# Gated convolution: the low-half split of the key products moves from the vector engine to a scalar-engine negation plus an accumulating GpSimd DMA, with its semaphores renamed and rewired

A Trainium2 kernel in raw Bass, reviewed for correctness before it was run.

## The reference

~~~python
import numpy as np
import jax
import jax.numpy as jnp
def _softmax(x, axis=-1):
    return jax.nn.softmax(x, axis=axis)
def _gelu(x):
    return jax.nn.gelu(x, approximate=True)
def _silu(x):
    return jax.nn.silu(x)
def _sigmoid(x):
    return jax.nn.sigmoid(x)
def _layernorm(x, axis=-1, eps=1e-05):
    m = jnp.mean(x, axis=axis, keepdims=True)
    v = jnp.var(x, axis=axis, keepdims=True)
    return (x - m) / jnp.sqrt(v + eps)
def _scatter_add(tgt, idx, src, axis=0):
    return tgt.at[idx].add(src)
def _segment_sum(src, seg, n):
    return jax.ops.segment_sum(src, seg, n)
kernel_name = 'mk_flamingo_gated_d1_seqx_r2_573eb0'
def setup_inputs(seed: int=0):
    np.random.seed(seed)
    _w = jnp.asarray
    def _rec_inputs():
        import jax
        import jax.numpy as jnp
        _rk = jax.random.key(seed)
        x = 0.0003765 + 1 * jax.random.normal(jax.random.fold_in(_rk, 1), (16, 512, 1024), jnp.float32)
        _lenS = 512 - jax.random.randint(jax.random.fold_in(_rk, 7), (16,), 0, max(1, 512 // 4) + 1, jnp.int32)
        _lenS2 = 512 - jax.random.randint(jax.random.fold_in(_rk, 8), (16,), 0, max(1, 512 // 4) + 1, jnp.int32)
        _ctx_2048P = jax.random.normal(jax.random.fold_in(_rk, 11), (16, 16, 1024), jnp.float32)
        _ctx_2048c = jax.random.dirichlet(jax.random.fold_in(_rk, 511), 0.3 * jnp.ones((16,), jnp.float32), (16, 512))
        _ctx_2048t = jnp.einsum('bsk,bkd->bsd', _ctx_2048c, _ctx_2048P)
        _ctx_2048t = _ctx_2048t * jax.lax.rsqrt(jnp.mean(jnp.square(_ctx_2048t)) + 1e-12) * 0.953939
        ctx_2048 = -0.000292821 + 1.00034 * (_ctx_2048t + 0.3 * jax.random.normal(jax.random.fold_in(_rk, 611), (16, 512, 1024), jnp.float32))
        _g = jax.random.normal(jax.random.fold_in(_rk, 9001), (2, 1), jnp.float32)
        _g = jnp.sign(_g) * jnp.maximum(jnp.abs(_g), 1.0) + (_g == 0) * 1.0
        g_xattn = _g[0]
        g_ffn = _g[1]
        return (x, ctx_2048, g_xattn, g_ffn)
    x, ctx_2048, g_xattn, g_ffn = _rec_inputs()
    def _L0_xattn_setup():
        import jax, jax.numpy as jnp
        import numpy as np
        key = jax.random.key(seed)
        k1, k2, k3, k4, k5 = jax.random.split(key, 5)
        B, D_MODEL, L = (2, 512, 1024)
        HEAD_DIM = 8
        H = D_MODEL // HEAD_DIM
        return {'k': jax.random.normal(k1, (B, D_MODEL, L), dtype=jnp.float32), 'v': jax.random.normal(k2, (B, D_MODEL, L), dtype=jnp.float32), 'q': jax.random.normal(k3, (B, D_MODEL, L), dtype=jnp.float32), 'ssm_kernel': jax.random.normal(k4, (H, L), dtype=jnp.float32), 'D': jax.random.normal(k5, (H,), dtype=jnp.float32), 'head_dim': HEAD_DIM}
    _L0_xattn_all = _L0_xattn_setup()
    _L0_xattn_in = {k: v for k, v in _L0_xattn_all.items() if k in ('ssm_kernel', 'D')}
    del _L0_xattn_all
    def _L0_ffn_setup():
        import jax, jax.numpy as jnp
        import numpy as np
        TOP_K = 2
        CAPACITY_FACTOR = 1.0
        def _ffn(x, w1, w2):
            h = x @ w1
            x1, x2 = jnp.split(h, 2, axis=-1)
            return x1 * jax.nn.silu(x2) @ w2
        key = jax.random.key(seed)
        ks = jax.random.split(key, 6)
        B, S, D, F, E_r, E_s = (4, 1024, 1024, 512, 7, 1)
        sc_in = 1.0 / np.sqrt(D)
        sc_mid = 1.0 / np.sqrt(F)
        return {'x': jax.random.normal(ks[0], (B, S, D), dtype=jnp.float32), 'gate_w': jax.random.normal(ks[1], (D, E_r), dtype=jnp.float32) * sc_in, 'expert_bias': jnp.zeros((E_r,), dtype=jnp.float32), 'shared_w1': jax.random.normal(ks[2], (E_s, D, 2 * F), dtype=jnp.float32) * sc_in, 'shared_w2': jax.random.normal(ks[3], (E_s, F, D), dtype=jnp.float32) * sc_mid, 'routed_w1': jax.random.normal(ks[4], (E_r, D, 2 * F), dtype=jnp.float32) * sc_in, 'routed_w2': jax.random.normal(ks[5], (E_r, F, D), dtype=jnp.float32) * sc_mid}
    _L0_ffn_all = _L0_ffn_setup()
    _L0_ffn_in = {k: v for k, v in _L0_ffn_all.items() if k in ('gate_w', 'expert_bias', 'shared_w1', 'shared_w2', 'routed_w1', 'routed_w2')}
    del _L0_ffn_all
    return {'x': x, 'ctx_2048': ctx_2048, 'g_xattn': g_xattn, 'g_ffn': g_ffn, 'L0_xattn_ssm_kernel': _L0_xattn_in['ssm_kernel'], 'L0_xattn_D': _L0_xattn_in['D'], 'L0_ffn_gate_w': _L0_ffn_in['gate_w'], 'L0_ffn_expert_bias': _L0_ffn_in['expert_bias'], 'L0_ffn_shared_w1': _L0_ffn_in['shared_w1'], 'L0_ffn_shared_w2': _L0_ffn_in['shared_w2'], 'L0_ffn_routed_w1': _L0_ffn_in['routed_w1'], 'L0_ffn_routed_w2': _L0_ffn_in['routed_w2']}
def reference(x, ctx_2048, g_xattn, g_ffn, L0_xattn_ssm_kernel, L0_xattn_D, L0_ffn_gate_w, L0_ffn_expert_bias, L0_ffn_shared_w1, L0_ffn_shared_w2, L0_ffn_routed_w1, L0_ffn_routed_w2):
    import jax
    import jax.numpy as jnp
    def _L0_xattn_ref(k, v, q, ssm_kernel, D, head_dim):
        import jax, jax.numpy as jnp
        import numpy as np
        B, HD, L = k.shape
        H = HD // head_dim
        fft_size = 2 * L
        k_ = k.reshape(B, H, head_dim, L)
        v_ = v.reshape(B, H, head_dim, L)
        q_ = q.reshape(B, H, head_dim, L)
        kv = jnp.einsum('bhil,bhjl->bijhl', k_, v_)
        kv_f = jnp.fft.rfft(kv, n=fft_size)
        kernel_f = jnp.fft.rfft(ssm_kernel, n=fft_size)
        y = jnp.fft.irfft(kv_f * kernel_f, n=fft_size)[..., :L]
        out = y + kv * D[None, None, None, :, None]
        out = jnp.einsum('bijhl,bhil->bjhl', out, q_)
        out = jnp.transpose(out, (0, 2, 1, 3)).reshape(B, H * head_dim, L)
        return out.astype(k.dtype)
    def _L0_ffn_ref(x, gate_w, expert_bias, shared_w1, shared_w2, routed_w1, routed_w2):
        import jax, jax.numpy as jnp
        import numpy as np
        TOP_K = 2
        CAPACITY_FACTOR = 1.0
        def _ffn(x, w1, w2):
            h = x @ w1
            x1, x2 = jnp.split(h, 2, axis=-1)
            return x1 * jax.nn.silu(x2) @ w2
        B, S, D = x.shape
        E_r = gate_w.shape[1]
        T = B * S
        capacity = max(1, int(CAPACITY_FACTOR * T / E_r))
        flat_x = x.reshape(T, D)
        shared_sum = jax.vmap(_ffn, in_axes=(None, 0, 0))(flat_x, shared_w1, shared_w2).sum(0)
        gate_logits = flat_x @ gate_w + expert_bias
        aff = jax.nn.sigmoid(gate_logits)
        _, topk_idx = jax.lax.top_k(aff, TOP_K)
        mask = (topk_idx[:, :, None] == jnp.arange(E_r)[None, None, :]).any(axis=1)
        score = jnp.where(mask, aff, -1.0).T
        _, sel_idx = jax.lax.top_k(score, capacity)
        kept = jnp.take_along_axis(mask.T, sel_idx, axis=1)
        w = jnp.where(kept, jnp.take_along_axis(aff.T, sel_idx, axis=1), 0.0)
        inp = flat_x[sel_idx]
        out = jax.vmap(_ffn)(inp, routed_w1, routed_w2)
        routed_sum = jnp.zeros_like(flat_x).at[sel_idx].add(out * w[:, :, None])
        return (shared_sum + routed_sum).reshape(B, S, D)
    x = x + jnp.tanh(g_xattn[0]) * _L0_xattn_ref(ctx_2048, ctx_2048, _layernorm(x, axis=-1), L0_xattn_ssm_kernel, L0_xattn_D, 8)
    x = x + jnp.tanh(g_ffn[0]) * _L0_ffn_ref(_layernorm(x, axis=-1), L0_ffn_gate_w, L0_ffn_expert_bias, L0_ffn_shared_w1, L0_ffn_shared_w2, L0_ffn_routed_w1, L0_ffn_routed_w2)
    return x
_drawn_inputs = setup_inputs
def setup_inputs(seed=0):
    import zlib
    import numpy as np
    out = dict(_drawn_inputs(seed))
    spreads = {'L0_ffn_expert_bias': (0.0, 0.8)}
    factors = {'L0_ffn_gate_w': 7.734,
     'L0_ffn_shared_w1': 5.918,
     'L0_ffn_shared_w2': 5.914,
     'L0_ffn_routed_w1': 7.207,
     'L0_ffn_routed_w2': 7.21}
    for name, (base, spread) in spreads.items():
        noise = np.random.default_rng([zlib.crc32(name.encode()), seed]).standard_normal(out[name].shape)
        drawn = base * np.exp(spread * noise) if base else spread * noise
        out[name] = jnp.asarray(drawn.astype(out[name].dtype))
    for name, factor in factors.items():
        out[name] = (out[name] * factor).astype(out[name].dtype)
    return out
~~~

## The kernel before

This version passed the check below.

Parts that the change does not touch are left out, as marked.

~~~python
import math
import numpy as np
import concourse.bass as bass
from concourse import mybir
from contextlib import ExitStack
F32 = mybir.dt.float32
F32R = mybir.dt.float32r
I32 = mybir.dt.int32
ALU = mybir.AluOpType
ACT = mybir.ActivationFunctionType
AX = mybir.AxisListType
P = 128
BANK = 512
HD = 8
PAIRS = HD * (HD + 1) // 2
EPS = 1e-5
LN = slice(0, 2)
PAD = 1152
class Pool:
    def __init__(self, nc, ctx, tag):
        self.nc, self.ctx, self.tag = nc, ctx, tag
    def sb(self, name, shape, dt=F32):
        return self.ctx.enter_context(self.nc.sbuf_tensor(f"{self.tag}_{name}", shape, dt))
    def ps(self, name, shape, dt=F32):
        return self.ctx.enter_context(self.nc.psum_tensor(f"{self.tag}_{name}", shape, dt))
    def sem(self, name):
        return self.ctx.enter_context(self.nc.semaphore(f"{self.tag}_{name}"))
def identity_steps(nc, pool, ident, made):
    nc.gpsimd.memset(ident[:, :], 0.0).then_inc(made, 1)
    pool.wait_ge(made, 1)
    nc.gpsimd.affine_select(out=ident[:, :], in_=ident[:, :], compare_op=ALU.not_equal, fill=1.0,
                            base=0, pattern=[[-1, P]], channel_multiplier=1).then_inc(made, 1)
def prepare_filters(nc, ssm_kernel, D, filt_hi, filt_lo, z_d, out):
    H, L = ssm_kernel.shape
    T = z_d.shape[0] - P
    with ExitStack() as ctx:
# ... lines 37 to 58 left out
        def _(dve):
            nc.vector.memset(full[:, :], 0.0).then_inc(cleared, 1)
            nc.vector.memset(zero[:, :], 0.0).then_inc(zeroed, 1)
            dve.wait_ge(loaded, 32)
            nc.vector.tensor_tensor(full[:, P - 1:P], full[:, P - 1:P], d[:, :], ALU.add).then_inc(tapped, 1)
            dve.wait_ge(tapped, 1)
            nc.vector.tensor_copy(hi[:, :], full[:, :]).then_inc(rounded, 1)
            dve.wait_ge(rounded, 1)
            nc.vector.tensor_tensor(lo[:, :], full[:, :], hi[:, :].bitcast(F32), ALU.subtract).then_inc(split, 1)
def gated_conv(nc, x, xT, cT, g_xattn, gate_w, expert_bias, filt_hi, filt_lo, z_d, zT_d, logit_d, out):
    B, S, L = x.shape
    H = S // HD
    NT = L // P
    G = NT // 2
    E = gate_w.shape[1]
    NB = B // 2
    D1 = HD // 2 - 1
    RUN = HD * (D1 + 1)
    QX = HD + D1
    M = G * B
    HALF = L // 2
# ... lines 80 to 86 left out
    with ExitStack() as ctx:
# ... lines 88 to 92 left out
        qx = [m.sb(f"qx{u}", [P, NT, B, QX]) for u in range(2)]
        kv = [m.sb(f"kv{s}", [P, G, B, PAIRS]) for s in range(2)]
        kv_hi = [m.sb(f"kv_hi{u}", [P, NT, B, PAIRS], F32R) for u in range(2)]
        kv_lo = [m.sb(f"kv_lo{u}", [P, NT, B, PAIRS], F32R) for u in range(2)]
        tz_hi = [m.sb(f"tz_hi{u}", [P, L], F32R) for u in range(2)]
        tz_lo = [m.sb(f"tz_lo{u}", [P, L], F32R) for u in range(2)]
# ... lines 99 to 113 left out
        mv = [m.sb(f"mv{k}", [P, 2]) for k in range(2)]
        root = [m.sb(f"root{k}", [P, 2]) for k in range(2)]
        psY = [m.ps(f"psY{u}", [P, 2, BANK]) for u in range(2)]
        psQ = m.ps("psQ", [P, BANK])
        psO = m.ps("psO", [P, BANK])
        psZ = m.ps("psZ", [P, BANK])
        psL = m.ps("psL", [P, BANK])
        const = m.sem("const")
        made = m.sem("made")
        gate = m.sem("gate")
        passed = m.sem("passed")
        x_in = [m.sem(f"x_in{u}") for u in range(2)]
        kT_in = m.sem("kT_in")
        tz_in = [m.sem(f"tz_in{u}") for u in range(2)]
        x1_out, z_out, zT_out, l_out = m.sem("x1_out"), m.sem("z_out"), m.sem("zT_out"), m.sem("l_out")
        kx_set = m.sem("kx_set")
        kv_set = m.sem("kv_set")
        sq_set = m.sem("sq_set")
        hi_set, lo_set = m.sem("hi_set"), m.sem("lo_set")
        y_done, y_set = m.sem("y_done"), m.sem("y_set")
        told = [m.sem(f"told{k}") for k in range(2)]
        rooted = [m.sem(f"rooted{k}") for k in range(2)]
        xhat_set = m.sem("xhat_set")
        q_turned, q_set = m.sem("q_turned"), m.sem("q_set")
        multiplied, added = m.sem("multiplied"), m.sem("added")
        o_turned = m.sem("o_turned")
        x1_set = m.sem("x1_set")
        z_set = m.sem("z_set")
        z_turned, zT_set = m.sem("z_turned"), m.sem("zT_set")
        l_done, l_set = m.sem("l_done"), m.sem("l_set")
        ROOT = 3
        block = ctx.enter_context(nc.Block())
        def keys_of(half):
            return slice((1 - half) * G, (2 - half) * G)
        def runs(t, half, offset, *dims):
            a = t[:, half * G:(half + 1) * G]
            return bass.AP(a.tensor, a.offset + offset, [a.ap[0], [QX, M], *dims])
# ... lines 151 to 165 left out
        def _(sp):
# ... lines 167 to 191 left out
            load_keys(1)
            def step(h, u, ahead, back, back2):
                if ahead:
                    load_filter(h + 1, 1 - u)
                if not (isinstance(h, int) and h >= H - 2):
# ... lines 197 to 199 left out
                if back:
                    store_x1(h - 1)
                if ahead:
                    load_x(h + 1, 1 - u)
                if back:
# ... lines 205 to 215 left out
            sp.wait_ge(l_out, 16)
        @block.gpsimd
        def _(pool):
            identity_steps(nc, pool, ident, made)
            nc.gpsimd.memset(eps[:, :], EPS).then_inc(made, 1)
            nc.gpsimd.memset(minus_half[:, :], -0.5).then_inc(made, 1)
            pool.wait_ge(made, 4)
            def roots(k, h):
                def link(ins, n):
                    ins.then_inc(rooted[k], 1)
                    pool.wait_ge(rooted[k], ROOT * h + n)
                pool.wait_ge(told[k], 3 * h + 3)
                wait(pool, xhat_set if k == 0 else z_set, h)
                link(nc.gpsimd.tensor_tensor(root[k][:, 0:1], mv[k][:, 1:2], eps[:, :], ALU.add), 1)
                link(nc.gpsimd.tensor_tensor(root[k][:, 0:1], root[k][:, 0:1], minus_half[:, :], ALU.pow), 2)
                pool.sem_inc(passed, 1)
                link(nc.gpsimd.tensor_scalar(root[k][:, 1:2], mv[k][:, 0:1], root[k][:, 0:1], -1.0,
                                             ALU.mult, ALU.mult), 3)
            roots(0, 0)
            def step(h, u, ahead, back, back2):
                if back:
                    roots(1, h - 1)
                if ahead:
                    roots(0, h + 1)
            steady(pool, step)
            roots(1, H - 1)
        @block.scalar
        def _(act):
            act.wait_ge(const, 48)
            act.wait_ge(made, 2)
            nc.scalar.activation(tg[:, :], g[:, :], ACT.Tanh).then_inc(gate, 1)
            def keys(h):
                act.wait_ge(kT_in, 16 * h + 16)
                wait(act, kv_set, 2 * h)
                nc.scalar.activation(kx[:, :, :, 0:HD].rearrange("p t b i -> p (t b) i"),
                                     kT[:, :, :, :].rearrange("p t b i -> p (t b) i"), ACT.Copy).then_inc(kx_set, 1)
            def keys_on(h):
                nc.scalar.activation(kx[:, :, :, HD:QX].rearrange("p t b i -> p (t b) i"),
                                     kT[:, :, :, 0:D1].rearrange("p t b i -> p (t b) i"), ACT.Copy).then_inc(kx_set, 1)
            def squares(h, half):
                act.wait_ge(kx_set, 2 * h + 2)
                wait(act, lo_set, 2 * (h - 1) + half + 1)
                nc.scalar.activation(kv[half][:, :, :, 0:HD].rearrange("p t b i -> p (t b) i"),
                                     kx[:, keys_of(half), :, 0:HD].rearrange("p t b i -> p (t b) i"),
                                     ACT.Square).then_inc(sq_set, 1)
            def high(h, u, half):
                act.wait_ge(kv_set, 2 * h + half + 1)
                act.wait_ge(sq_set, 2 * h + half + 1)
                wait(act, y_done, NT * (h - 1))
                nc.scalar.activation(kv_hi[u][:, keys_of(half)].rearrange("p t b i -> p (t b i)"),
                                     kv[half][:, :, :, :].rearrange("p t b i -> p (t b i)"), ACT.Copy).then_inc(hi_set, 1)
            def conv_out(h, a):
                act.wait_ge(y_done, NT * h + a + 1)
                if a % G == 0:
                    wait(act, multiplied, 2 * (h - 1) + a // G + 1)
                nc.scalar.activation(y[a // G][:, a % G].rearrange("p (c b) i -> p c (b i)", c=2),
                                     psY[a % 2][:, :, 0:NB * PAIRS], ACT.Copy).then_inc(y_set, 1)
            def normal_x(h, u):
                act.wait_ge(rooted[0], ROOT * h + ROOT)
                wait(act, q_turned, 2 * h)
                nc.scalar.activation(xhat[:, :], xn[u][:, :], ACT.Identity, bias=root[0][:, 1:2],
                                     scale=root[0][:, 0:1]).then_inc(xhat_set, 1)
            def queries(h, u, half):
                act.wait_ge(q_turned, 2 * h + half + 1)
                wait(act, multiplied, 2 * (h - 2) + half + 1)
                rows = qx[u][:, half * G:(half + 1) * G].rearrange("p t b i -> p (t b) i")
                src = psQ[:, :].rearrange("p (m i) -> p m i", i=HD)
                nc.scalar.activation(rows[:, :, 0:HD], src, ACT.Copy).then_inc(q_set, 1)
                nc.scalar.activation(rows[:, :, HD:QX], src[:, :, 0:D1], ACT.Copy).then_inc(q_set, 1)
            def normal_x1(h):
                act.wait_ge(rooted[1], ROOT * h + ROOT)
                wait(act, z_out, 16 * h)
                wait(act, z_turned, 2 * h)
                nc.scalar.activation(z[:, :], x1[:, :], ACT.Identity, bias=root[1][:, 1:2],
                                     scale=root[1][:, 0:1]).then_inc(z_set, 1)
            def columns(h, half):
                act.wait_ge(z_turned, 2 * h + half + 1)
                if half == 0:
                    wait(act, zT_out, 16 * h)
                    wait(act, l_done, h)
                nc.scalar.activation(zT[:, half * G:(half + 1) * G, :].rearrange("p t n -> p (t n)"), psZ[:, :],
                                     ACT.Copy).then_inc(zT_set, 1)
            keys(0)
            keys_on(0)
            squares(0, 0)
            squares(0, 1)
            high(0, 0, 0)
            high(0, 0, 1)
            def step(h, u, ahead, back, back2):
                if back2:
                    columns(h - 2, 1)
                conv_out(h, 0)
                if ahead:
                    keys(h + 1)
                conv_out(h, 1)
                if ahead:
                    keys_on(h + 1)
                normal_x(h, u)
                if ahead:
                    squares(h + 1, 0)
                conv_out(h, 2)
                queries(h, u, 0)
                if ahead:
                    high(h + 1, 1 - u, 0)
                conv_out(h, 3)
                queries(h, u, 1)
                if ahead:
                    squares(h + 1, 1)
                conv_out(h, 4)
                if ahead:
                    high(h + 1, 1 - u, 1)
                conv_out(h, 5)
                if back:
                    normal_x1(h - 1)
                conv_out(h, 6)
                if back:
                    columns(h - 1, 0)
                conv_out(h, 7)
            steady(act, step)
            columns(H - 2, 1)
            normal_x1(H - 1)
            columns(H - 1, 0)
            columns(H - 1, 1)
        @block.vector
        def _(dve):
            def tell(k, h, half, src):
                if half == 0:
                    wait(dve, rooted[k], ROOT * h)
                nc.vector.bn_stats(stats[k][:, half, :], src[:, half * HALF:(half + 1) * HALF]).then_inc(told[k], 1)
            def tell_all(k, h):
                dve.wait_ge(told[k], 3 * h + 2)
                dve.sem_inc(passed, 1)
                nc.vector.bn_aggr(mv[k][:, :], stats[k][:, :, :].rearrange("p a b -> p (a b)")).then_inc(told[k], 1)
            def tell_x(h, u):
                dve.wait_ge(x_in[u], uses(h, u))
                tell(0, h, 0, xn[u])
                tell(0, h, 1, xn[u])
                tell_all(0, h)
            def low(h, u, half):
                dve.wait_ge(hi_set, 2 * h + half + 1)
                nc.vector.tensor_tensor(kv_lo[u][:, keys_of(half)].rearrange("p t b i -> p (t b i)"),
                                        kv[half][:, :, :, :].rearrange("p t b i -> p (t b i)"),
                                        kv_hi[u][:, keys_of(half)].rearrange("p t b i -> p (t b i)").bitcast(F32),
                                        ALU.subtract).then_inc(lo_set, 1)
            def multiply(h, u, half):
                dve.wait_ge(y_set, NT * h + G * (half + 1))
                dve.wait_ge(q_set, 4 * h + 2 * (half + 1))
                wait(dve, added, 3 * (2 * h + half))
                ys = y[half][:, :, :, :].rearrange("p t b i -> p (t b) i")
                near = ys[:, :, 0:RUN].rearrange("p m (d i) -> p m d i", i=HD)
                far = ys[:, :, RUN:PAIRS]
                base = prod[:, :, :]
                def place(first, *dims):
                    return bass.AP(base.tensor, base.offset + first, [base.ap[0], [HD * HD, M], *dims])
                nc.vector.tensor_tensor(place(0, [HD, D1 + 1], [1, HD]), near,
                                        runs(qx[u], half, 0, [1, D1 + 1], [1, HD]), ALU.mult)
                nc.vector.tensor_tensor(place(RUN + 1, [HD + 1, D1], [1, HD]), near[:, :, 1:D1 + 1, :],
                                        runs(qx[u], half, 0, [0, D1], [1, HD]), ALU.mult)
                nc.vector.tensor_tensor(place(RUN, [HD + 1, HD // 2]), far,
                                        runs(qx[u], half, HD // 2, [1, HD // 2]), ALU.mult)
                nc.vector.tensor_tensor(place(HD * HD - HD // 2, [1, HD // 2]), far,
                                        runs(qx[u], half, 0, [1, HD // 2]), ALU.mult).then_inc(multiplied, 1)
            def add_up(h, half):
                n = 3 * (2 * h + half)
                dve.wait_ge(multiplied, 2 * h + half + 1)
                nc.vector.tensor_tensor(prod[:, :, 0:32], prod[:, :, 0:32], prod[:, :, 32:64], ALU.add).then_inc(added, 1)
                dve.wait_ge(added, n + 1)
                nc.vector.tensor_tensor(prod[:, :, 0:16], prod[:, :, 0:16], prod[:, :, 16:32], ALU.add).then_inc(added, 1)
                dve.wait_ge(added, n + 2)
                wait(dve, o_turned, 2 * (h - 1) + half + 1)
                nc.vector.tensor_tensor(oT[half][:, :, :].rearrange("p t (b j) -> p (t b) j", j=HD),
                                        prod[:, :, 0:HD], prod[:, :, HD:2 * HD], ALU.add).then_inc(added, 1)
            def residual(h, u, half):
                cols = slice(half * HALF, (half + 1) * HALF)
                dve.wait_ge(o_turned, 2 * h + half + 1)
                if half == 0:
                    dve.wait_ge(x_in[u], uses(h, u))
                    wait(dve, x1_out, 16 * h)
                    wait(dve, z_set, h)
                nc.vector.scalar_tensor_tensor(out=x1[:, cols], in0=psO[:, :], scalar=tg[:, 0:1], in1=xn[u][:, cols],
                                               op0=ALU.mult, op1=ALU.add).then_inc(x1_set, 1)
                dve.wait_ge(x1_set, 2 * h + half + 1)
                tell(1, h, half, x1)
                if half == 1:
                    tell_all(1, h)
            def logits(h):
                dve.wait_ge(l_done, h + 1)
                nc.vector.tensor_tensor(logit[:, h, :], psL[:, 0:E], bias[:, :], ALU.add).then_inc(l_set, 1)
            def pairs(h, half):
                dve.wait_ge(kx_set, 2 * h + 2)
                wait(dve, lo_set, 2 * (h - 1) + half + 1)
                tiles = keys_of(half).start // G
                dst = kv[half][:, :, :, :].rearrange("p t b i -> p (t b) i")
                nc.vector.tensor_tensor(dst[:, :, HD:RUN].rearrange("p m (d i) -> p m d i", i=HD),
                                        runs(kx, tiles, 0, [0, D1], [1, HD]), runs(kx, tiles, 1, [1, D1], [1, HD]),
                                        ALU.mult)
                nc.vector.tensor_tensor(dst[:, :, RUN:PAIRS], runs(kx, tiles, 0, [1, HD // 2]),
                                        runs(kx, tiles, HD // 2, [1, HD // 2]), ALU.mult).then_inc(kv_set, 1)
            pairs(0, 0)
            pairs(0, 1)
            tell_x(0, 0)
            low(0, 0, 0)
            low(0, 0, 1)
            dve.wait_ge(gate, 1)
            dve.wait_ge(const, 48)
            def step(h, u, ahead, back, back2):
                if back:
                    residual(h - 1, 1 - u, 0)
                    multiply(h - 1, 1 - u, 1)
                if ahead:
                    pairs(h + 1, 0)
                if back:
                    add_up(h - 1, 1)
                if ahead:
                    pairs(h + 1, 1)
                    low(h + 1, 1 - u, 0)
                if back2:
                    logits(h - 2)
                if back:
                    residual(h - 1, 1 - u, 1)
                multiply(h, u, 0)
                add_up(h, 0)
                if ahead:
                    tell_x(h + 1, 1 - u)
                    low(h + 1, 1 - u, 1)
            steady(dve, step)
            residual(H - 1, 1, 0)
            multiply(H - 1, 1, 1)
            add_up(H - 1, 1)
            logits(H - 2)
            residual(H - 1, 1, 1)
            logits(H - 1)
        @block.tensor
        def _(pe):
            def conv(h, u, a):
                if a == 0:
                    pe.wait_ge(hi_set, 2 * h + 1)
                    pe.wait_ge(lo_set, 2 * h + 1)
                    pe.wait_ge(tz_in[u], 2 * uses(h, u))
                if a == G:
                    pe.wait_ge(hi_set, 2 * h + 2)
                    pe.wait_ge(lo_set, 2 * h + 2)
                wait(pe, y_set, NT * h + a - 1)
                for c in range(a + 1):
                    for half in range(2):
                        acc = psY[a % 2][:, half, 0:NB * PAIRS]
                        d = (a - c) * P
                        hi = kv_hi[u][:, NT - 1 - c, half * NB:(half + 1) * NB, :].rearrange("p b i -> p (b i)")
                        lo = kv_lo[u][:, NT - 1 - c, half * NB:(half + 1) * NB, :].rearrange("p b i -> p (b i)")
                        nc.tensor.matmul(acc, tz_hi[u][:, d:d + P], hi, start=(c == 0), stop=False)
                        nc.tensor.matmul(acc, tz_hi[u][:, d:d + P], lo, start=False, stop=False)
                        last = nc.tensor.matmul(acc, tz_lo[u][:, d:d + P], hi, start=False, stop=(c == a))
                last.then_inc(y_done, 1)
            def turn_x(h, half):
                pe.wait_ge(xhat_set, h + 1)
                wait(pe, q_set, 4 * h + 2 * half)
                for t in range(G):
                    cols = slice(half * HALF + t * P, half * HALF + (t + 1) * P)
                    last = nc.tensor.transpose(psQ[:, t * P:(t + 1) * P], xhat[:, cols], ident[:, :])
                last.then_inc(q_turned, 1)
# ... lines 476 to 495 left out
            pe.wait_ge(const, 48)
            def step(h, u, ahead, back, back2):
                conv(h, u, 0)
                conv(h, u, 1)
# ... lines 500 to 522 left out
def experts(nc, zT_d, z_d, logit_d, list_d, g_ffn, shared_w1, shared_w2, routed_w1, routed_w2, out,
            capacity, slots, H):
    D, F2 = shared_w1.shape[1:]
    F = F2 // 2
    E = routed_w1.shape[0]
    C, FC = D // P, F // P
    GE = 5
    M = slots // (2 * GE)
    TILES = E * 2 * GE
    GS = H // 2
    HALF = D // 2
    B = P // HD
    T = B * H * HD
    S = H * HD
    BITS = 30
    FIRST = 2 + 4
    SEARCH = 1 + (BITS - FIRST) // 8
    GR = 2 * SEARCH + 1
# ... lines 541 to 543 left out
    with ExitStack() as ctx:
# ... lines 545 to 563 left out
        lists = m.sb("lists", [M, TILES, 2], I32)
        scale = m.sb("scale", [M, TILES])
        stage_i = [m.sb(f"stage_i{n}", [P, 1], I32) for n in range(2)]
        stage_p = [m.sb(f"stage_p{n}", [P, 2], I32) for n in range(2)]
# ... lines 568 to 614 left out
        gate = m.sem("gate")
        passed = m.sem("passed")
        logit_in = m.sem("logit_in")
        numbered = m.sem("numbered")
# ... lines 619 to 654 left out
        LAST = GS + E * GE
        BIG = float(1 << 22)
        SCORE_STEPS = 13 + 3 * (E - 1)
        BIT_STEPS = 6
# ... lines 659 to 688 left out
        def _(sp):
# ... lines 690 to 743 left out
            for t in range(2):
                sp.wait_ge(stored[t], 16 * GS)
                sp.sem_inc(y_free, 1)
            load_w2(1, routed_w2[0])
            with sp.Fori(2, E + 1) as n:
                load_w1(n, routed_w1[n - 1])
                load_w2(n, routed_w2[n - 1])
        @block.gpsimd
        def _(pool):
            for number, pattern, base_, up_ in ((irow, [[0, P]], 0, 1), (icol, [[1, P]], 0, 0),
                                               (itok, [[HD, H]], 0, 1), (iexp, [[slots, E]], 0, 0)):
                nc.gpsimd.iota(number, pattern, base=base_, channel_multiplier=up_).then_inc(numbered, 1)
            identity_steps(nc, pool, ident, made)
            nc.gpsimd.iota(lists[:, :, 0], [[0, TILES]], base=T, channel_multiplier=1).then_inc(list_made, 1)
            nc.gpsimd.memset(lists[:, :, 1], 0).then_inc(list_made, 1)
            pool.wait_ge(list_init, 16)
            pool.wait_ge(routed, 1)
            def scatter_column(h):
                for n in range(2):
                    nc.gpsimd.tensor_copy(stage_i[n][:, :], slot_of[:, bass.ds(h, 1), n:n + 1].rearrange("p a b -> p (a b)")).then_inc(staged, 1)
                    nc.gpsimd.tensor_copy(stage_p[n][:, :], pay[:, bass.ds(h, 1), n, :].rearrange("p a b -> p (a b)")).then_inc(staged, 1)
                    pool.wait_ge(staged, h * 4 + (2 * n + 2))
                    pool.sem_inc(passed, 1)
                    wait(pool, scattered[1 - n], h * 16 + 16 * n)
                    pool.sem_inc(passed, 1)
                    nc.gpsimd.indirect_dma_start(list_d, bass.IndirectOffsetOnAxis(stage_i[n][:, 0:1], 0),
                                                 stage_p[n][:, :], None).then_inc(scattered[n], 16)
            scatter_column(0)
# ... lines 772 to 777 left out
            def gather(k):
                r = k - GS
                for t in range(2):
                    pool.wait_ge(zh_set, 2 * k + t - 1)
                    pool.wait_ge(zl_set, 2 * k + t - 1)
                    nc.gpsimd.tensor_copy(get_i[t][:, :], lists[:, bass.ds(2 * r + t, 1), 0]).then_inc(got, 1)
                    pool.wait_ge(got, 2 * r + (t + 1))
                    pool.sem_inc(passed, 1)
                    nc.gpsimd.indirect_dma_start(zin[t][0:M, :], None, z_d,
                                                 bass.IndirectOffsetOnAxis(get_i[t][:, 0:1], 0)).then_inc(z_got[t], 16)
            def scatter(k):
                r = k - GS
                for t in range(2):
                    pool.wait_ge(y_set, 4 * k + (2 * t + 2))
                    nc.gpsimd.tensor_copy(add_i[t][:, :], lists[:, bass.ds(2 * r + t, 1), 0]).then_inc(put, 1)
                    pool.wait_ge(put, 2 * r + (t + 1))
                    pool.sem_inc(passed, 1)
                    nc.gpsimd.indirect_dma_start(out, bass.IndirectOffsetOnAxis(add_i[t][:, 0:1], 0),
                                                 y[t][0:M, :], None, compute_op=ALU.add).then_inc(added, 16)
                    pool.wait_ge(added, 16 * (2 * r + (t + 1)))
                    pool.sem_inc(y_free, 1)
            for k in range(GS, GS + 4):
                gather(k)
# ... lines 801 to 811 left out
        def _(act):
# ... lines 813 to 815 left out
            nc.scalar.activation(aff[:, :, :], logit.rearrange("p h e -> p e h"), ACT.Exp,
                                 scale=-1.0).then_inc(negexp, 1)
            def w1_high(n):
                for j in range(FC):
                    act.wait_ge(w1_in[j], 32 * (n + 1))
                    for b in range(2):
                        nc.scalar.activation(w1h[:, :, block_cols(j, b)], raw1[:, :, block_cols(j, b)],
                                             ACT.Copy).then_inc(w1h_set, 1)
            def w2_high(n, c, k):
                if c == 0:
                    act.wait_ge(w2_in, 16 * (n + 1))
                    wait(act, down, 4 * k)
                nc.scalar.activation(w2h[:, c, :], raw2[:, c, :], ACT.Copy).then_inc(w2h_set, 1)
            def split(k, u, t, kind):
                w = width(kind)
                wait(act, up, FC * (k - 1))
                if kind == "shared":
                    act.wait_ge(z_in[t], 16 * (k + 1))
                    nc.scalar.activation(zh[u][:, :, t * w:(t + 1) * w],
                                         zin[t][:, :].rearrange("p (c n) -> p c n", c=C), ACT.Copy).then_inc(zh_set, 1)
                else:
                    act.wait_ge(z_turned, 2 * (k - GS) + (t + 1))
                    nc.scalar.activation(zh[u][:, :, t * w:(t + 1) * w].rearrange("p (b c) n -> p b c n", b=2),
                                         psT[:, :, 0:C // 2 * w].rearrange("p b (c n) -> p b c n", n=w),
                                         ACT.Copy).then_inc(zh_set, 1)
            def swish(k, j, w):
                act.wait_ge(up, FC * k + (j + 1))
                wait(act, gated, FC * k + (j - 1))
                nc.scalar.activation(act_s[j % 2][:, 0:2 * w], ps1[j % 2][:, 1, 0:2 * w], ACT.Silu).then_inc(silu, 1)
            def high(k, u, j, w):
                act.wait_ge(gated, FC * k + (j + 1))
                wait(act, down, 4 * (k - 1))
                nc.scalar.activation(hh[u][:, j, 0:2 * w], hid[j % 2][:, 0:2 * w], ACT.Copy).then_inc(hh_set, 1)
            def group(k, u, n, i, kind, next_kind, places=()):
                w = width(kind)
# ... lines 851 to 883 left out
        def _(dve):
# ... lines 885 to 890 left out
            def make_scores():
# ... lines 892 to 898 left out
                v.tensor_copy(base[:, :], iexp)
                v.tensor_scalar(spare[:, :], itok[:, 0:1].to_broadcast([P, H]), float(E * slots), None, ALU.add)
                link(v.tensor_scalar(ibat, irow, 3, None, ALU.logical_shift_right))
                link(v.tensor_copy(rb, ibat))
                link(v.tensor_scalar(ibat, icol, 3, None, ALU.logical_shift_right))
                link(v.tensor_copy(cb, ibat))
                link(v.scalar_tensor_tensor(out=token[:, :], in0=rb[:, 0:H], scalar=float(S - HD),
                                            in1=token[:, :], op0=ALU.mult, op1=ALU.add))
                v.tensor_tensor(same[:, :], rb, cb, ALU.is_equal)
                v.tensor_tensor(before[:, :], rb, cb, ALU.is_lt)
                link(v.tensor_tensor(under[:, :], row, col, ALU.is_lt))
                link(v.tensor_tensor(under[:, :], under[:, :], same[:, :], ALU.mult))
                dve.wait_ge(negexp, 1)
                link(v.tensor_scalar(aff[:, :, :], aff[:, :, :], 1.0, None, ALU.add))
                link(v.reciprocal(aff[:, :, :], aff[:, :, :]))
                link(v.memset(rank, 0.0))
                for d in range(1, E):
                    lower, upper = slice(0, E - d), slice(d, E)
                    link(v.tensor_tensor(beat[:, lower, :], aff[:, lower, :], aff[:, upper, :], ALU.is_ge))
                    link(v.tensor_tensor(rank[:, upper, :], rank[:, upper, :], beat[:, lower, :], ALU.add))
                    link(v.scalar_tensor_tensor(out=rank[:, lower, :].rearrange("p e h -> p (e h)"),
                                                in0=rank[:, lower, :].rearrange("p e h -> p (e h)"), scalar=1.0,
# ... lines 921 to 927 left out
            def find_bit(i):
# ... lines 929 to 932 left out
                step(v.tensor_tensor(cmp, score[:, :, :],
                                     cand[:, :].bitcast(F32).unsqueeze(2).to_broadcast([P, E, H]), ALU.is_ge), 2)
                v.tensor_reduce(count[:, :], cmp, AX.X, ALU.add).then_inc(counted, 1)
                step(v.tensor_scalar(bit[:, :], bit[:, :], 1, None, ALU.logical_shift_right), 3)
                dve.wait_ge(tallied, i + 1)
# ... lines 938 to 947 left out
            def scan_ends(what):
                link(v.tensor_copy(scan[1], scan[0][:, :, H - 1:H].to_broadcast([P, E, H])))
                v.tensor_tensor(scan[0], scan[0], what, ALU.subtract).then_inc(counted, 1)
            def weigh(which, of, n):
                link(v.tensor_tensor(cmp, of, which.unsqueeze(1).to_broadcast([P, E, H]), ALU.is_equal))
# ... lines 953 to 965 left out
            def route(step):
# ... lines 967 to 970 left out
                elif step == "compare":
# ... lines 972 to 974 left out
                    link(v.tensor_tensor(over, score[:, :, :], limit, ALU.is_gt))
                    v.tensor_reduce(count[:, :], over, AX.X, ALU.add).then_inc(counted, 1)
                elif step == "scan ties":
                    scan_columns(ties, strides[:split_at])
# ... lines 979 to 1016 left out
            def w1_low(n, q):
                dve.wait_ge(w1h_set, 2 * FC * n + (q + 1))
                cols = block_cols(q // 2, q % 2)
                nc.vector.tensor_tensor(w1l[:, :, cols], raw1[:, :, cols], w1h[:, :, cols].bitcast(F32),
                                        ALU.subtract).then_inc(w1l_set, 1)
            def w2_low(n, c):
                dve.wait_ge(w2h_set, FC * n + (c + 1))
                nc.vector.tensor_tensor(w2l[:, c, :], raw2[:, c, :], w2h[:, c, :].bitcast(F32),
                                        ALU.subtract).then_inc(w2l_set, 1)
            def split(k, u, t, kind):
                w = width(kind)
                dve.wait_ge(zh_set, 2 * k + (t + 1))
                if kind == "shared":
                    nc.vector.tensor_tensor(zl[u][:, :, t * w:(t + 1) * w],
                                            zin[t][:, :].rearrange("p (c n) -> p c n", c=C),
                                            zh[u][:, :, t * w:(t + 1) * w].bitcast(F32),
                                            ALU.subtract).then_inc(zl_set, 1)
                else:
                    nc.vector.tensor_tensor(zl[u][:, :, t * w:(t + 1) * w].rearrange("p (b c) n -> p b c n", b=2),
                                            psT[:, :, 0:C // 2 * w].rearrange("p b (c n) -> p b c n", n=w),
                                            zh[u][:, :, t * w:(t + 1) * w].rearrange("p (b c) n -> p b c n", b=2).bitcast(F32),
                                            ALU.subtract).then_inc(zl_set, 1)
            def gate_up(k, j, w):
                dve.wait_ge(silu, FC * k + (j + 1))
                wait(dve, hl_set, FC * k + (j - 1))
                nc.vector.tensor_tensor(hid[j % 2][:, 0:2 * w], ps1[j % 2][:, 0, 0:2 * w],
                                        act_s[j % 2][:, 0:2 * w], ALU.mult).then_inc(gated, 1)
            def low(k, u, j, w):
                dve.wait_ge(hh_set, FC * k + (j + 1))
                nc.vector.tensor_tensor(hl[u][:, j, 0:2 * w], hid[j % 2][:, 0:2 * w],
                                        hh[u][:, j, 0:2 * w].bitcast(F32), ALU.subtract).then_inc(hl_set, 1)
            def result(k, t, half, kind):
                dve.wait_ge(down, 4 * k + (2 * t + half + 1))
                cols = slice(half * HALF, (half + 1) * HALF)
                if kind == "shared":
                    dve.wait_ge(res_in[t], 16 * k + 16)
                    nc.vector.scalar_tensor_tensor(out=y[t][:, cols], in0=ps2[t][:, half, 0:HALF], scalar=tg[:, 0:1],
                                                   in1=y[t][:, cols], op0=ALU.mult, op1=ALU.add).then_inc(y_set, 1)
                else:
                    r = k - GS
                    dve.wait_ge(y_free, 2 * r + (t + 1))
                    nc.vector.tensor_scalar(y[t][0:M, cols], ps2[t][0:M, half, 0:HALF],
                                            scale[:, bass.ds(2 * r + t, 1)], None, ALU.mult).then_inc(y_set, 1)
            def results(k, kind, n, blocks):
                per = -(-len(blocks) // 4)
# ... lines 1062 to 1183 left out
def build(nc, x, xT, cT, g_xattn, g_ffn, ssm_kernel, D, gate_w, expert_bias, shared_w1, shared_w2,
          routed_w1, routed_w2, out):
    B, S, L = x.shape
    H, T, E = S // HD, B * S, gate_w.shape[1]
    capacity = max(1, T // E)
    slots = -(-capacity // 10) * 10
    def scratch(name, shape, dt=F32):
        return nc.dram_tensor(name, shape, dt).ap()
# ... lines 1192 to 1200 left out
_INS = ["x", "xT", "cT", "g_xattn", "g_ffn", "L0_xattn_ssm_kernel", "L0_xattn_D", "L0_ffn_gate_w",
        "L0_ffn_expert_bias", "L0_ffn_shared_w1", "L0_ffn_shared_w2", "L0_ffn_routed_w1", "L0_ffn_routed_w2"]
def head_tiles(a):
    B, S, L = a.shape
    return a.reshape(B, S // HD, HD, L // P, P).transpose(1, 4, 3, 0, 2).reshape(S // HD, P, L // P, B * HD)
def kernel(**inputs):
# ... lines 1207 to 1213 left out
    for name in _INS:
        a = np.ascontiguousarray(laid[name])
        arrays[f"in_{name}"] = a
        args.append(nc.dram_tensor(f"in_{name}", a.shape, mybir.dt.from_np(a.dtype), kind="ExternalInput").ap())
    B, S, L = laid["x"].shape
    out = nc.dram_tensor("out_0", (B * S + P, L), F32, kind="ExternalOutput").ap()
# ... lines 1220 to 1223 left out
~~~

## The change

The vector engine is relieved of the two `low` subtractions per head. The scalar engine writes `-kv_hi` into `kv_lo` with a Copy at `scale=-1.0`, and a GpSimd-issued DMA with `accum_op=ALU.add` then adds `kv` onto it, leaving `kv - kv_hi`. `minus_set` tells the pool queue that the negated half is ready. `lo_in` counts finished DMAs for the tensor engine and for the writers that refill `kv`.

~~~diff
--- before.py
+++ after.py
@@ -128,9 +128,9 @@
         x1_out, z_out, zT_out, l_out = m.sem("x1_out"), m.sem("z_out"), m.sem("zT_out"), m.sem("l_out")
         kx_set = m.sem("kx_set")
         kv_set = m.sem("kv_set")
         sq_set = m.sem("sq_set")
-        hi_set, lo_set = m.sem("hi_set"), m.sem("lo_set")
+        hi_set, minus_set, lo_in = m.sem("hi_set"), m.sem("minus_set"), m.sem("lo_in")
         y_done, y_set = m.sem("y_done"), m.sem("y_set")
         told = [m.sem(f"told{k}") for k in range(2)]
         rooted = [m.sem(f"rooted{k}") for k in range(2)]
         xhat_set = m.sem("xhat_set")
@@ -230,13 +230,25 @@
                 link(nc.gpsimd.tensor_tensor(root[k][:, 0:1], root[k][:, 0:1], minus_half[:, :], ALU.pow), 2)
                 pool.sem_inc(passed, 1)
                 link(nc.gpsimd.tensor_scalar(root[k][:, 1:2], mv[k][:, 0:1], root[k][:, 0:1], -1.0,
                                              ALU.mult, ALU.mult), 3)
+            def add_low(h, u, half):
+                pool.wait_ge(minus_set, 2 * h + half + 1)
+                pool.sem_inc(passed, 1)
+                nc.gpsimd.dma_start(
+                    kv_lo[u][:, keys_of(half)].rearrange("p t b i -> p (t b i)").rearrange("p (x n) -> p x n", x=2).bitcast(F32),
+                    kv[half][:, :, :, :].rearrange("p t b i -> p (t b i)").rearrange("p (x n) -> p x n", x=2),
+                    accum_op=ALU.add, max_dma_last_dim=8192).then_inc(lo_in, 16)
+            add_low(0, 0, 0)
+            add_low(0, 0, 1)
             roots(0, 0)
             def step(h, u, ahead, back, back2):
+                if ahead:
+                    add_low(h + 1, 1 - u, 0)
                 if back:
                     roots(1, h - 1)
                 if ahead:
+                    add_low(h + 1, 1 - u, 1)
                     roots(0, h + 1)
             steady(pool, step)
             roots(1, H - 1)
         @block.scalar
@@ -253,9 +265,9 @@
                 nc.scalar.activation(kx[:, :, :, HD:QX].rearrange("p t b i -> p (t b) i"),
                                      kT[:, :, :, 0:D1].rearrange("p t b i -> p (t b) i"), ACT.Copy).then_inc(kx_set, 1)
             def squares(h, half):
                 act.wait_ge(kx_set, 2 * h + 2)
-                wait(act, lo_set, 2 * (h - 1) + half + 1)
+                wait(act, lo_in, 16 * (2 * (h - 1) + half + 1))
                 nc.scalar.activation(kv[half][:, :, :, 0:HD].rearrange("p t b i -> p (t b) i"),
                                      kx[:, keys_of(half), :, 0:HD].rearrange("p t b i -> p (t b) i"),
                                      ACT.Square).then_inc(sq_set, 1)
             def high(h, u, half):
@@ -263,8 +275,13 @@
                 act.wait_ge(sq_set, 2 * h + half + 1)
                 wait(act, y_done, NT * (h - 1))
                 nc.scalar.activation(kv_hi[u][:, keys_of(half)].rearrange("p t b i -> p (t b i)"),
                                      kv[half][:, :, :, :].rearrange("p t b i -> p (t b i)"), ACT.Copy).then_inc(hi_set, 1)
+            def minus_high(h, u, half):
+                act.wait_ge(hi_set, 2 * h + half + 1)
+                nc.scalar.activation(kv_lo[u][:, keys_of(half)].rearrange("p t b i -> p (t b i)"),
+                                     kv_hi[u][:, keys_of(half)].rearrange("p t b i -> p (t b i)").bitcast(F32),
+                                     ACT.Copy, scale=-1.0).then_inc(minus_set, 1)
             def conv_out(h, a):
                 act.wait_ge(y_done, NT * h + a + 1)
                 if a % G == 0:
                     wait(act, multiplied, 2 * (h - 1) + a // G + 1)
@@ -299,9 +316,11 @@
             keys_on(0)
             squares(0, 0)
             squares(0, 1)
             high(0, 0, 0)
+            minus_high(0, 0, 0)
             high(0, 0, 1)
+            minus_high(0, 0, 1)
             def step(h, u, ahead, back, back2):
                 if back2:
                     columns(h - 2, 1)
                 conv_out(h, 0)
@@ -319,15 +338,18 @@
                     high(h + 1, 1 - u, 0)
                 conv_out(h, 3)
                 queries(h, u, 1)
                 if ahead:
+                    minus_high(h + 1, 1 - u, 0)
                     squares(h + 1, 1)
                 conv_out(h, 4)
                 if ahead:
                     high(h + 1, 1 - u, 1)
                 conv_out(h, 5)
                 if back:
                     normal_x1(h - 1)
+                if ahead:
+                    minus_high(h + 1, 1 - u, 1)
                 conv_out(h, 6)
                 if back:
                     columns(h - 1, 0)
                 conv_out(h, 7)
@@ -350,14 +372,8 @@
                 dve.wait_ge(x_in[u], uses(h, u))
                 tell(0, h, 0, xn[u])
                 tell(0, h, 1, xn[u])
                 tell_all(0, h)
-            def low(h, u, half):
-                dve.wait_ge(hi_set, 2 * h + half + 1)
-                nc.vector.tensor_tensor(kv_lo[u][:, keys_of(half)].rearrange("p t b i -> p (t b i)"),
-                                        kv[half][:, :, :, :].rearrange("p t b i -> p (t b i)"),
-                                        kv_hi[u][:, keys_of(half)].rearrange("p t b i -> p (t b i)").bitcast(F32),
-                                        ALU.subtract).then_inc(lo_set, 1)
             def multiply(h, u, half):
                 dve.wait_ge(y_set, NT * h + G * (half + 1))
                 dve.wait_ge(q_set, 4 * h + 2 * (half + 1))
                 wait(dve, added, 3 * (2 * h + half))
@@ -402,9 +418,9 @@
                 dve.wait_ge(l_done, h + 1)
                 nc.vector.tensor_tensor(logit[:, h, :], psL[:, 0:E], bias[:, :], ALU.add).then_inc(l_set, 1)
             def pairs(h, half):
                 dve.wait_ge(kx_set, 2 * h + 2)
-                wait(dve, lo_set, 2 * (h - 1) + half + 1)
+                wait(dve, lo_in, 16 * (2 * (h - 1) + half + 1))
                 tiles = keys_of(half).start // G
                 dst = kv[half][:, :, :, :].rearrange("p t b i -> p (t b) i")
                 nc.vector.tensor_tensor(dst[:, :, HD:RUN].rearrange("p m (d i) -> p m d i", i=HD),
                                         runs(kx, tiles, 0, [0, D1], [1, HD]), runs(kx, tiles, 1, [1, D1], [1, HD]),
@@ -413,10 +429,8 @@
                                         runs(kx, tiles, HD // 2, [1, HD // 2]), ALU.mult).then_inc(kv_set, 1)
             pairs(0, 0)
             pairs(0, 1)
             tell_x(0, 0)
-            low(0, 0, 0)
-            low(0, 0, 1)
             dve.wait_ge(gate, 1)
             dve.wait_ge(const, 48)
             def step(h, u, ahead, back, back2):
                 if back:
@@ -427,18 +441,16 @@
                 if back:
                     add_up(h - 1, 1)
                 if ahead:
                     pairs(h + 1, 1)
-                    low(h + 1, 1 - u, 0)
                 if back2:
                     logits(h - 2)
                 if back:
                     residual(h - 1, 1 - u, 1)
                 multiply(h, u, 0)
                 add_up(h, 0)
                 if ahead:
                     tell_x(h + 1, 1 - u)
-                    low(h + 1, 1 - u, 1)
             steady(dve, step)
             residual(H - 1, 1, 0)
             multiply(H - 1, 1, 1)
             add_up(H - 1, 1)
@@ -449,13 +461,13 @@
         def _(pe):
             def conv(h, u, a):
                 if a == 0:
                     pe.wait_ge(hi_set, 2 * h + 1)
-                    pe.wait_ge(lo_set, 2 * h + 1)
+                    pe.wait_ge(lo_in, 16 * (2 * h + 1))
                     pe.wait_ge(tz_in[u], 2 * uses(h, u))
                 if a == G:
                     pe.wait_ge(hi_set, 2 * h + 2)
-                    pe.wait_ge(lo_set, 2 * h + 2)
+                    pe.wait_ge(lo_in, 16 * (2 * h + 2))
                 wait(pe, y_set, NT * h + a - 1)
                 for c in range(a + 1):
                     for half in range(2):
                         acc = psY[a % 2][:, half, 0:NB * PAIRS]
~~~

## The check

The check is the build for the chip, then a run in the instruction-level simulator with its race detector on. The run must end, and the outputs must be finite and agree with the reference within bounds. The ways it can end:

A. it passes
B. a data race: two accesses to the same memory (SBUF, PSUM or DRAM) that nothing orders, a PSUM bank conflict among them
C. a semaphore race: a wait that different increments can meet, or an increment or clear that is not ordered with a wait and can change what the wait sees
D. deadlock or hang: instructions wait on each other for ever, whether the build finds the cycle, the simulator stops, or the run times out
E. NaN or inf turns up in an output or on the way
F. wrong values: finite, but they differ from the reference by more than the check allows
G. a read of memory that was never written or still holds another tile's data, or an access out of bounds
H. the build refuses the kernel: no space, an operand or instruction that the hardware rules do not allow, or a check of the builder such as low-precision accumulation
I. the chip stops the program with an error

## The review, before the run

**Completion count of the new DMAs (least trusted).** Both halves of every head end in `.then_inc(lo_in, 16)` on one semaphore. Consumers wait for intermediate values:
- `pe.wait_ge(lo_in, 16 * (2 * h + 1))` at `a == 0`;
- `wait(act, lo_in, 16 * (2 * (h - 1) + half + 1))` in `squares`, and the same on DVE in `pairs`.

These waits are sound only if the half-1 DMA cannot add to the count before the half-0 DMA has landed.

Prologue: `add_low(0, 0, 0)` starts after `minus_set` 1 and `add_low(0, 0, 1)` after `minus_set` 2. ACT reaches 2 through `high(0, 0, 1)` and `minus_high(0, 0, 1)`, and neither waits on `lo_in`. Pool does not wait on it either. Each DMA moves 128 × 2304 × 4 B, about 1.2 MB, so roughly 5 µs. Two ACT passes over 2304 elements take about 4 µs, so overlap is realistic. The tensor engine then waits for 16 while up to 32 increments are pending from two transfers.

Steady trips: between the two DMAs of head h+1, ACT's `squares(h + 1, 1)` waits for 16·(2h+2), which covers only head h. Pool's `roots(1, h - 1)` waits on `told` and `z_set`. Nothing waits for 16·(2h+3) before the second issue.

The Trainium skill's page "DMA: Bandwidth & Descriptors" says that a DMA's 16 increments come from engines finishing independently, and that two transfers in flight on one semaphore can satisfy the earlier transfer's wait too soon. Sharing the Pool queue does not order their completion. Elsewhere the kernel gives overlapping transfers that are waited for separately their own semaphores (`x_in[u]`, `tz_in[u]`, `z_got[t]`). `lo_in` needed one per half. The old `lo_set` was safe because DVE finishes its increments in order.

**kv_lo reuse.** `minus_high(h+1)` follows `high(h+1)` on ACT, which waited for `y_done` NT·h, so conv(h−1) has finished with that buffer. The two halves are disjoint tile ranges. Safe.

**kv before the DMA reads it.** `high` waits for `kv_set` and `sq_set`, `minus_high` waits for `hi_set`, and the DMA waits for `minus_set`. The chain is complete. Refilling `kv` relies on `lo_in` and inherits the doubt above.

**kv_hi.** ACT and PE both only read it after `hi_set`. The next write waits for `y_done`. Safe.

**Deadlock.** Pool now blocks in `add_low(h+1, ·, 0)` before `roots(1, h-1)`. ACT reaches `minus_high(h+1, 0)` before `normal_x1(h-1)`, and nothing visible ahead of it needs that root. `normal_x1(h-1)` precedes `minus_high(h+1, 1)`, and Pool runs `roots(1, h-1)` before the matching `add_low`. `roots(0, h+1)` is needed only in the next trip. No cycle found, although some of the PE order is not shown.

**Counts.** H = 64 gives 128 DMAs, and `lo_in` ends at 2048, which is the last `a == G` wait. `minus_set` ends at 128. First-trip waits on `lo_in` are −16 and 0, which the helper must treat as absent just as it did −1 and 0.

**DMA legality.** Accumulation is issued from GpSimd, as required. Both sides are viewed as F32, so there is no cast. 2304 splits as 2 × 1152, below the 2048-element accumulate limit. Some risk remains in a builder rule about unrounded F32 bytes feeding an F32R matmul, or in how `max_dma_last_dim` is treated.

**Numerics and initialisation.** `-kv_hi` is exact and the sum is the same difference as before, now without F32R rounding on write. The low part has few significant bits, so the error is negligible. The accumulate reads bytes that ACT has already written.

Chances: A 17%, B 8%, C 60%, D 3%, E 1%, F 2%, G 1%, H 7%, I 1%.

Forecast: C.

## The result

The version failed with a semaphore race.

~~~text
SemaphoreRace: PE (I-1752) waits for semaphore $125 att_lo_in >= 16, which can be met by Pool (I-289) (incremented it to 16) and also by Pool (I-292) (incremented it to 32): on hardware the wait may pass after either.
~~~

## The repair

A later version passed the same check. Against the failing version:

~~~diff
--- before.py
+++ after.py
@@ -123,19 +123,19 @@
         gate = m.sem("gate")
         passed = m.sem("passed")
         x_in = [m.sem(f"x_in{u}") for u in range(2)]
         kT_in = m.sem("kT_in")
         tz_in = [m.sem(f"tz_in{u}") for u in range(2)]
         x1_out, z_out, zT_out, l_out = m.sem("x1_out"), m.sem("z_out"), m.sem("zT_out"), m.sem("l_out")
         kx_set = m.sem("kx_set")
         kv_set = m.sem("kv_set")
         sq_set = m.sem("sq_set")
-        hi_set, minus_set, lo_in = m.sem("hi_set"), m.sem("minus_set"), m.sem("lo_in")
+        hi_set, minus_set, lo_in = m.sem("hi_set"), m.sem("minus_set"), [m.sem(f"lo_in{k}") for k in range(2)]
         y_done, y_set = m.sem("y_done"), m.sem("y_set")
         told = [m.sem(f"told{k}") for k in range(2)]
         rooted = [m.sem(f"rooted{k}") for k in range(2)]
         xhat_set = m.sem("xhat_set")
         q_turned, q_set = m.sem("q_turned"), m.sem("q_set")
         multiplied, added = m.sem("multiplied"), m.sem("added")
         o_turned = m.sem("o_turned")
         x1_set = m.sem("x1_set")
         z_set = m.sem("z_set")
@@ -231,19 +231,19 @@
                 pool.sem_inc(passed, 1)
                 link(nc.gpsimd.tensor_scalar(root[k][:, 1:2], mv[k][:, 0:1], root[k][:, 0:1], -1.0,
                                              ALU.mult, ALU.mult), 3)
             def add_low(h, u, half):
                 pool.wait_ge(minus_set, 2 * h + half + 1)
                 pool.sem_inc(passed, 1)
                 nc.gpsimd.dma_start(
                     kv_lo[u][:, keys_of(half)].rearrange("p t b i -> p (t b i)").rearrange("p (x n) -> p x n", x=2).bitcast(F32),
                     kv[half][:, :, :, :].rearrange("p t b i -> p (t b i)").rearrange("p (x n) -> p x n", x=2),
-                    accum_op=ALU.add, max_dma_last_dim=8192).then_inc(lo_in, 16)
+                    accum_op=ALU.add, max_dma_last_dim=8192).then_inc(lo_in[half], 16)
             add_low(0, 0, 0)
             add_low(0, 0, 1)
             roots(0, 0)
             def step(h, u, ahead, back, back2):
                 if ahead:
                     add_low(h + 1, 1 - u, 0)
                 if back:
                     roots(1, h - 1)
                 if ahead:
@@ -260,19 +260,19 @@
                 act.wait_ge(kT_in, 16 * h + 16)
                 wait(act, kv_set, 2 * h)
                 nc.scalar.activation(kx[:, :, :, 0:HD].rearrange("p t b i -> p (t b) i"),
                                      kT[:, :, :, :].rearrange("p t b i -> p (t b) i"), ACT.Copy).then_inc(kx_set, 1)
             def keys_on(h):
                 nc.scalar.activation(kx[:, :, :, HD:QX].rearrange("p t b i -> p (t b) i"),
                                      kT[:, :, :, 0:D1].rearrange("p t b i -> p (t b) i"), ACT.Copy).then_inc(kx_set, 1)
             def squares(h, half):
                 act.wait_ge(kx_set, 2 * h + 2)
-                wait(act, lo_in, 16 * (2 * (h - 1) + half + 1))
+                wait(act, lo_in[half], 16 * h)
                 nc.scalar.activation(kv[half][:, :, :, 0:HD].rearrange("p t b i -> p (t b) i"),
                                      kx[:, keys_of(half), :, 0:HD].rearrange("p t b i -> p (t b) i"),
                                      ACT.Square).then_inc(sq_set, 1)
             def high(h, u, half):
                 act.wait_ge(kv_set, 2 * h + half + 1)
                 act.wait_ge(sq_set, 2 * h + half + 1)
                 wait(act, y_done, NT * (h - 1))
                 nc.scalar.activation(kv_hi[u][:, keys_of(half)].rearrange("p t b i -> p (t b i)"),
                                      kv[half][:, :, :, :].rearrange("p t b i -> p (t b i)"), ACT.Copy).then_inc(hi_set, 1)
@@ -413,19 +413,19 @@
                 dve.wait_ge(x1_set, 2 * h + half + 1)
                 tell(1, h, half, x1)
                 if half == 1:
                     tell_all(1, h)
             def logits(h):
                 dve.wait_ge(l_done, h + 1)
                 nc.vector.tensor_tensor(logit[:, h, :], psL[:, 0:E], bias[:, :], ALU.add).then_inc(l_set, 1)
             def pairs(h, half):
                 dve.wait_ge(kx_set, 2 * h + 2)
-                wait(dve, lo_in, 16 * (2 * (h - 1) + half + 1))
+                wait(dve, lo_in[half], 16 * h)
                 tiles = keys_of(half).start // G
                 dst = kv[half][:, :, :, :].rearrange("p t b i -> p (t b) i")
                 nc.vector.tensor_tensor(dst[:, :, HD:RUN].rearrange("p m (d i) -> p m d i", i=HD),
                                         runs(kx, tiles, 0, [0, D1], [1, HD]), runs(kx, tiles, 1, [1, D1], [1, HD]),
                                         ALU.mult)
                 nc.vector.tensor_tensor(dst[:, :, RUN:PAIRS], runs(kx, tiles, 0, [1, HD // 2]),
                                         runs(kx, tiles, HD // 2, [1, HD // 2]), ALU.mult).then_inc(kv_set, 1)
             pairs(0, 0)
             pairs(0, 1)
@@ -456,23 +456,23 @@
             add_up(H - 1, 1)
             logits(H - 2)
             residual(H - 1, 1, 1)
             logits(H - 1)
         @block.tensor
         def _(pe):
             def conv(h, u, a):
                 if a == 0:
                     pe.wait_ge(hi_set, 2 * h + 1)
-                    pe.wait_ge(lo_in, 16 * (2 * h + 1))
+                    pe.wait_ge(lo_in[0], 16 * h + 16)
                     pe.wait_ge(tz_in[u], 2 * uses(h, u))
                 if a == G:
                     pe.wait_ge(hi_set, 2 * h + 2)
-                    pe.wait_ge(lo_in, 16 * (2 * h + 2))
+                    pe.wait_ge(lo_in[1], 16 * h + 16)
                 wait(pe, y_set, NT * h + a - 1)
                 for c in range(a + 1):
                     for half in range(2):
                         acc = psY[a % 2][:, half, 0:NB * PAIRS]
                         d = (a - c) * P
                         hi = kv_hi[u][:, NT - 1 - c, half * NB:(half + 1) * NB, :].rearrange("p b i -> p (b i)")
                         lo = kv_lo[u][:, NT - 1 - c, half * NB:(half + 1) * NB, :].rearrange("p b i -> p (b i)")
                         nc.tensor.matmul(acc, tz_hi[u][:, d:d + P], hi, start=(c == 0), stop=False)
                         nc.tensor.matmul(acc, tz_hi[u][:, d:d + P], lo, start=False, stop=False)
~~~

## Why

**The lines.** `add_low` ends every transfer, of either half, with `.then_inc(lo_in, 16)` on one semaphore. The tensor engine waits for the first half alone with `pe.wait_ge(lo_in, 16 * (2 * h + 1))`. That wait is sound only if the half-1 transfer cannot add to `lo_in` before the half-0 transfer has landed.

**The order of events.** On the tensor engine, the only wait for 16 is the one in `conv` at h = 0, `a == 0`. The increments "to 16" and "to 32" are the first two on `lo_in`, so they belong to `add_low(0, 0, 0)` and `add_low(0, 0, 1)`.

The pool queue issues the first once `minus_set` is 1 and the second once it is 2. ACT brings `minus_set` to 2 through `high(0, 0, 1)` and `minus_high(0, 0, 1)`. Neither waits on `lo_in`, and `add_low` itself waits only on `minus_set`. The second issue is therefore ordered after the first issue, not after the first completion. Both transfers can be in flight with 32 increments pending, and either can carry the count to 16. The message names these two increments and says that the wait may pass after either.

The old `low` did not have this problem. DVE made one increment of 1 per finished subtraction, on a single in-order queue.

**Later heads.** The same gap stands between the halves of head h+1. `squares(h + 1, 1)` and `pairs(h + 1, 1)` wait for 16·(2h+2), which covers only head h. Nothing printed waits for 16·(2h+3) before the second issue. The message reports only the first pair.

**The repair.** It declares `lo_in` as two semaphores and increments with `.then_inc(lo_in[half], 16)`. The tensor engine waits for `lo_in[0]` at `a == 0` and for `lo_in[1]` at `a == G`, each at `16 * h + 16`. Half 1 can no longer help to meet a wait for half 0.

Successive heads on one semaphore are ordered by waits in the code:
- `squares(h+1, half)` waits for `lo_in[half]` at 16·(h+1), the full count of head h on that half.
- `high(h+1, …)` waits for the matching `sq_set`, and `minus_high` waits for `hi_set`.
- `add_low(h+1, …)` waits for the matching `minus_set`.

So head h+1's transfer for a half is issued only after head h's transfer for that half has fully landed. The wait for 16h+16 has exactly one transfer that can complete it.

This cures the race rather than silencing the check, because each wait now means that one particular transfer has finished. Every changed line belongs to it. The changes in `squares` and `pairs` translate their thresholds to the per-half count, and the one in `squares` also supplies the ordering above. The negation, the DMA operands and the order of calls are unchanged, so the passing run clears them as well.

**Another form, not run.** A `pool.wait_ge(lo_in, 16 * (2 * h + half))` before each issue would keep one semaphore, at the cost of running the transfers one at a time.

**Not settled.** The evidence does not say whether the check would also have named the later heads, or the `lo_in` waits in `squares` and `pairs`.

## On a chip

It can do harm on a chip: the Trainium skill's page "DMA: Bandwidth & Descriptors" says a transfer's 16 increments come from engines that finish independently, and that two transfers in flight on one semaphore can meet the earlier one's wait before its data has landed. By the code, bytes of `kv_lo` not yet accumulated still hold `-kv_hi`, so the `tz_hi` products of `hi` and `lo` would cancel there, an error far larger than rounding. How often the two transfers really overlap that way is not run.

## The review in hindsight

The review named the cause, the semaphore and the letter. The deciding step was to ask what holds back the second issue. It followed ACT through `high(0, 0, 1)` and `minus_high(0, 0, 1)`, found that "neither waits on `lo_in`", and set that against a tensor-engine wait of 16 with up to 32 increments pending. That is the pair of increments the tool printed.

It also followed the steady trips to the missing wait for 16·(2h+3), and it said that `lo_in` needed one semaphore per half, which is what the repair does. Its comparison with `x_in[u]` and `z_got[t]` pointed the same way. The places it left with some risk, namely a builder rule about unrounded F32 bytes feeding an F32R matmul and the treatment of `max_dma_last_dim`, passed unchanged in the repaired version, and so did the new order of waits on the pool queue, where it had found no cycle.

## What to carry to other kernels

When work moves from an engine instruction to a DMA, do not carry its counting semaphore over merely by multiplying the thresholds by 16. An in-order engine finishes its increments in order, while two DMAs on one queue may complete their increments intermixed. For each wait on a DMA semaphore, find the line that stops the next transfer on that semaphore from being issued before the awaited one has landed. If there is none, and the wait is not for the total of all the transfers that can be in flight, give each transfer that can be in flight its own semaphore or wait before issuing the next.
